# A change to a kernel

A Trainium2 kernel in raw Bass. Each change is traced through the code before it is run; then its result is given, and at the end why.

## The inputs

From the reference program:

~~~python
kernel_name = 'mk_gnn_ffn_d4_gnn_r16_9f5d5f'
~~~

The reference program's inputs, by name, type and shape:

~~~text
x: float32 [625, 768]
src: int32 [10000]
dst: int32 [10000]
edge_type_3: int32 [10000]
node_type_3: int32 [625]
L0_gnn_t: float32 []
L0_gnn_W1: float32 [768, 1536]
L0_gnn_b1: float32 [1536]
L0_gnn_bn_gamma: float32 [1536]
L0_gnn_bn_beta: float32 [1536]
L0_gnn_bn_mean: float32 [1536]
L0_gnn_bn_var: float32 [1536]
L0_gnn_W2: float32 [1536, 768]
L0_gnn_b2: float32 [768]
L0_ffn_gate_w: float32 [8, 768]
L0_ffn_w1: float32 [8, 768, 192]
L0_ffn_b1: float32 [8, 192]
L0_ffn_w2: float32 [8, 192, 768]
L0_ffn_b2: float32 [8, 768]
L1_gnn_W1: float32 [768, 768]
L1_gnn_b1: float32 [768]
L1_gnn_W2: float32 [768, 768]
L1_gnn_b2: float32 [768]
L1_ffn_router_w: float32 [8, 768]
L1_ffn_w1: float32 [8, 128, 768]
L1_ffn_w2: float32 [8, 768, 128]
L2_gnn_W1: float32 [1024, 768]
L2_gnn_att_src1: float32 [8, 128]
L2_gnn_att_dst1: float32 [8, 128]
L2_gnn_b1: float32 [1024]
L2_gnn_W2: float32 [768, 1024]
L2_gnn_att_src2: float32 [1, 768]
L2_gnn_att_dst2: float32 [1, 768]
L2_gnn_b2: float32 [768]
L2_ffn_slot_params: float32 [768, 8, 4]
L2_ffn_scale: float32 []
L2_ffn_W_down: float32 [8, 768, 96]
L2_ffn_b_down: float32 [8, 96]
L2_ffn_W_up: float32 [8, 96, 768]
L2_ffn_b_up: float32 [8, 768]
L3_gnn_node_emb: float32 [3, 128]
L3_gnn_w_rel1: float32 [3, 896, 896]
L3_gnn_w_root1: float32 [896, 896]
L3_gnn_b1: float32 [896]
L3_gnn_w_rel2: float32 [3, 896, 768]
L3_gnn_w_root2: float32 [896, 768]
L3_gnn_b2: float32 [768]
L3_gnn_w_rel3: float32 [3, 768, 768]
L3_gnn_w_root3: float32 [768, 768]
L3_gnn_b3: float32 [768]
L3_ffn_gate_w: float32 [8, 768]
L3_ffn_w1: float32 [8, 768, 192]
L3_ffn_b1: float32 [8, 192]
L3_ffn_w2: float32 [8, 192, 768]
L3_ffn_b2: float32 [8, 768]
~~~

## The kernel

This version passes the check below. Parts that the changes do not touch are left out, as marked.

~~~python
import numpy as np
import concourse.bass as bass
import concourse.mybir as mybir
from concourse.alu_op_type import AluOpType as ALU
from contextlib import ExitStack
f32, f32r = mybir.dt.float32, mybir.dt.float32r
bf16, i16, i32, u32 = mybir.dt.bfloat16, mybir.dt.int16, mybir.dt.int32, mybir.dt.uint32
ACT = mybir.ActivationFunctionType
AX = mybir.AxisListType
P = 128
NODES, D = 625, 768
NT, TN = 5, 125
NP = NODES + 1
CH = [(0, 314), (314, 312)]
KD = D // P
# ... lines 16 to 41 left out
TYPE_DIM = 128
D1 = D + TYPE_DIM
K1 = D1 // P
RELS = 3
EXPERTS = 8
HEADS, HEAD_DIM = 8, 128
SLOTS = 32
SLOT_H = 96
# ... lines 50 to 65 left out
CONSTS = 25
# ... lines 67 to 82 left out
FIRST_UNIT, at = {}, 0
# ... lines 84 to 86 left out
UNITS_A, UNITS_B = FIRST_UNIT["d", "g3a"], down_units("g3a")
UNITS = at
UNITS_C = UNITS - UNITS_A - UNITS_B
# ... lines 90 to 96 stand in the diff
def job_of(s, j):
    if s == "g0" and j < 6:
        return j % 3, j // 3
    return j // 2, j % 2
def half_tiles(c):
    first = [(0, 0), (0, 1), (1, 0), (1, 1)] if c == 0 else [(0, 0), (1, 0), (0, 1), (1, 1)]
    return first + [(2, 0), (2, 1), (3, 0), (4, 0), (3, 1), (4, 1)]
def plan_groups():
# ... lines 105 to 108 left out
    def add(label, idx, sem, value, held=False, b=None):
# ... lines 110 to 119 left out
    def turned_behind(label, sem, following, first=0, between=None):
        several(label, NT, sem, first)
# ... lines 122 to 124 left out
        for n in range(NT):
            add(label, NT + n, sem, first + NT + n + 1)
# ... lines 127 to 134 left out
    def several(label, n, sem, first=0, per=1):
        for i in range(n):
            add(label, i, sem, first + (i + 1) * per)
    def several_from(label, first, n, sem):
        for i in range(first, first + n):
            add(label, i, sem, i + 1)
    def sweep(label, before_last=()):
# ... lines 142 to 167 left out
    def pairs(label, first=0, n=2):
# ... lines 169 to 237 left out
    several("g2q_agg", 2 * NT, "g2_x")
    several("f2_xT", 2 * NT, "f2_xT_low")
    several("f2_logitsT", 2, "f2_logitsT_read")
# ... lines 241 to 248 stand in the diff
    several("R", R_DRAINS, "R_taken")
    for key, k in (("g3a", K1), ("g3b", K1), ("g3c", KD)):
        several(key + "_hT", 2 * NT, key + "_hT_low")
        several(key + "_root", 2 * NT, key + "_acc", 0)
# ... lines 253 to 265 left out
def families():
    table = {}
    def family(kind, totals):
        base = 0
# ... lines 270 to 292 left out
    for kind, n in (("routed", 1), ("routerT_read", 2), ("shifted", 1), ("exp", 1), ("probs", 1), ("combine", 4),
                    ("cT_pad", 1), ("combineT", NT), ("cpad_clear", 1)):
        family(kind, each("f0 f1 f3", n))
    family("bias_full", [("g0", 16), ("f0", 64), ("g1", 16), ("g1b", 16), ("g2", 16), ("f2", 16), ("g3a", 16),
                         ("g3b", 16), ("g3c", 16), ("f3", 64)])
# ... lines 298 to 309 stand in the diff
    family("nodes", each("g3b g3c", 2 * NT))
    family("acc", each("g3a g3b g3c", 2 * NT * FEEDS))
# ... lines 312 to 324 left out
def network(nc, x_in, edges_in, wa, wb, wc, cols_in, bias_in, rows_in, att_in, scalars_in, w_down_in,
            w_up_in, emb_in, types_in, w1_in, w2_in, heads_in, out):
    ctx = ExitStack()
    with ctx:
        sems = {}
        def S(event):
            name = FAMILY.get(event, (event, 0))[0]
            if name not in sems:
                sems[name] = ctx.enter_context(nc.semaphore(name))
            return sems[name]
        def E(event, count):
            return S(event), count + FAMILY.get(event, (event, 0))[1]
# ... lines 337 to 342 left out
        def region(nbytes):
            off = top[0]
# ... lines 345 to 348 left out
        def at_(name, shape, dt, off):
            return nc.alloc_sbuf_tensor_at(name, shape, dt, offset=off)
        def new(name, shape, dt=f32):
# ... lines 352 to 354 left out
        HT = region(2 * 12 * NP * 4)
        NM = region(2 * NT * D1 * 4)
# ... lines 357 to 362 left out
        xn = at_("xn", [TN, NT, D], f32, HT)
# ... lines 364 to 396 left out
        folded_2 = at_("folded_2", [P, HEADS, 64], f32r, HT + 8 * NP * 4 + 7520)
        w1_first = at_("w1_first", [P, 6, D], f32, XT + 15360)
        w2_rows = at_("w2_rows", [P, HEADS, D], f32, HT + 15360)
        att_2 = at_("att_2", [P, 2, D], f32, HT + 39936)
# ... lines 401 to 407 stand in the diff
        w_lo = new("w_lo", [P, RING, UNIT_WIDE], f32r)
        bias_off = region(D1 * 4)
        bias = at_("bias", [P, D1], f32, bias_off)
# ... lines 411 to 415 left out
        ident = new("ident", [P, P])
# ... lines 417 to 419 left out
        def nm_new(name, shape, dt):
            off = nm_at[0]
# ... lines 422 to 435 left out
        sp_tmp = at_("sp_tmp", [P, KD, SLOTS], f32, tmp_off)
        sp_hi = at_("sp_hi", [P, KD, SLOTS], f32r, tmp_off + 5984)
        sp_lo = at_("sp_lo", [P, KD, SLOTS], f32r, tmp_off + 6752)
# ... lines 439 to 445 left out
        t_col, slot_scale, tiny, rounder, unrounder = (sm(1) for _ in range(5))
# ... lines 447 to 456 left out
        no_edge, slot_sum, unoffset = sm(NT), sm(KD * 4), sm(1)
# ... lines 458 to 472 left out
                       [:, lead:].rearrange("p (t c) -> p t c", t=2) for i in range(2)]
        head_T = at_("head_T", [P, NODES], f32, ht_lo_off + 8 * NP * 4 + 4096 + 1632)
# ... lines 475 to 493 stand in the diff
        r_src = at_("r_src", [P, R_SLOTS, NODES], bf16, XT)
        r_dst = at_("r_dst", [P, R_SLOTS, NP], bf16, XT + up32(R_SLOTS * NODES * 2))
        r_fraction = at_("r_fraction", [TN, 2 + NT * NP], f32, HT + 17920 + NT * NP * 4 - 8)[:, 2:].rearrange(
# ... lines 497 to 515 left out
        def bank(label, i):
            return banks[WHERE[label, i][0]]
# ... lines 518 to 525 left out
        def col(name, i=None):
            a, b = COLS[name]
            return cols[:, a:b] if i is None else cols[:, a + i:a + i + 1]
        def await_group(engine, label, i):
            engine.wait_ge(*E("group_closed", CLOSED[label, i] + 1))
        def f(ap):
            return ap.bitcast(f32)
# ... lines 533 to 545 left out
        def _(sp):
            sp.dma_start(e_int[:], edges_in).then_inc(S("edges_loaded"), 16)
            for n in range(NT):
                sp.dma_start(x[:, n], x_in[n * P:(n + 1) * P]).then_inc(S(f"x_loaded{n}"), 16)
            sp.dma_start(cols[:], cols_in).then_inc(S("cols_loaded"), 16)
            def load(first, src, width):
                def body(u, q, k):
                    sp.wait_ge(*E("unit_split", u - RING + 1))
# ... lines 554 to 556 left out
            for k in range(RING):
                sp.dma_start(raw[:, k, 0:UNIT], wa[k]).then_inc(S(f"raw_full{k}"), 16)
            ring_units(sp, RING, UNITS_A - RING, load(0, wa, UNIT))
            sp.wait_ge(*E("g2_h2", 2 * NT))
            sp.wait_ge(*E("g2q_prob", NT))
# ... lines 562 to 568 stand in the diff
                at = slice(c * 384, (c + 1) * 384)
                for n in range(NT):
                    sp.wait_ge(*E("f3_x", NT * c + n + 1))
                    for a, b in ((0, 112), (112, TN)):
                        sp.dma_start(out[n * TN + a:n * TN + b, at], x[a:b, n, at]).then_inc(S("stored"), 16)
            sp.wait_ge(*E("stored", 16 * 4 * NT))
        @block.gpsimd
        def _(pool):
            pool.iota(iota[:], pattern=[[1, NP]], base=0, channel_multiplier=0).then_inc(S("consts"), 1)
            pool.iota(idx8[:, 0:8].bitcast(i32), pattern=[[1, 8]], base=0, channel_multiplier=0).then_inc(S("consts"), 1)
            pool.iota(idx8[:, 8:9].bitcast(i32), pattern=[[0, 1]], base=0, channel_multiplier=1).then_inc(S("consts"), 1)
# ... lines 580 to 583 left out
            pool.affine_select(out=ident[:], in_=ones, compare_op=ALU.is_equal, fill=0.0, base=0,
                               pattern=[[-1, P]], channel_multiplier=1).then_inc(S("consts"), 1)
            pool.affine_select(out=sel8[0:8, :].rearrange("p (e s) -> p e s", e=8),
                               in_=sel8[0:8, :].rearrange("p (e s) -> p e s", e=8), compare_op=ALU.is_equal,
                               fill=0.0, base=0, pattern=[[-1, 8], [0, 4]], channel_multiplier=1
                               ).then_inc(S("consts"), 1)
            made = 5
            for q in range(4):
                rows = slice(32 * q, 32 * q + 4)
                for kind, a, b, first in ((0, 0, P, True), (1, 0, 64, True), (1, 64, P, False), (2, 0, P, False)):
                    pool.wait_ge(*E("consts", made))
                    made += 1
                    pool.affine_select(out=pat[rows, kind, a:b], in_=ones[rows, a:b],
                                       compare_op=ALU.is_ge, fill=0.0, base=1 if first else -2,
                                       pattern=[[0, b - a]], channel_multiplier=-1 if first else 1
                                       ).then_inc(S("consts"), 1)
                rows = slice(32 * q, 32 * q + 32)
                pool.wait_ge(*E("consts", made))
                made += 1
                pool.affine_select(out=is_low[rows], in_=ones[rows, 0:1], compare_op=ALU.is_ge, fill=0.0, base=-4,
                                   pattern=[[0, 1]], channel_multiplier=1).then_inc(S("consts"), 1)
            pool.wait_ge(*E("consts", made))
            def split(width, before=0):
                def body(u, q, k):
# ... lines 608 to 610 left out
                    pool.tensor_tensor(w_hi[:, k, 0:width], raw[:, k, 0:width],
                                       ones[:, 0:1].to_broadcast([P, width]), ALU.mult).then_inc(S("unit_high"), 1)
                    pool.wait_ge(*E("unit_high", u + 1 - before))
                    pool.tensor_tensor(w_lo[:, k, 0:width], raw[:, k, 0:width], f(w_hi[:, k, 0:width]),
                                       ALU.subtract).then_inc(S("unit_split"), 1)
# ... lines 616 to 629 left out
            for i, u in enumerate(range(shared, after)):
# ... lines 631 to 633 left out
                pool.wait_ge(*E("unit_rounded", i + 1))
                pool.tensor_tensor(w_lo[:, k, 0:UNIT], raw[:, k, 0:UNIT], f(w_hi[:, k, 0:UNIT]),
                                   ALU.subtract).then_inc(S("unit_split"), 1)
            second = FIRST_UNIT["d", "g2b"]
            for u in range(after, second):
# ... lines 639 to 644 stand in the diff
        def _(act):
            def fill_bias(name, row, width):
                act.dma_start(bias[:, 0:width], bias_in[row:row + 1, 0:width].to_broadcast([P, width])
# ... lines 648 to 652 left out
            def root_of_variance(s):
                act.wait_ge(*E(s + "_var", 1))
                act.activation(rstd[0:TN], rstd[0:TN], ACT.Sqrt).then_inc(S(s + "_std"), 1)
            def tile_high(label, k, n):
                for i, (a, b) in ((2 * n, (0, 4)), (2 * n + 1, (4, k))):
                    await_group(act, label, i)
                    act.activation(xT_hi[:, a:b, n * TN:(n + 1) * TN],
                                   bank(label, i)[:, 0:(b - a) * TN].rearrange("p (k n) -> p k n", n=TN),
                                   ACT.Copy).then_inc(S(label + "_high"), 1)
# ... lines 662 to 664 left out
            def normal_rows(s):
                for n in range(NT + TURN_LAG):
                    if n < NT:
# ... lines 668 to 673 left out
                        if s == "g1":
                            act.wait_ge(*E("g1_xn", n + 1))
                            act.activation(nm_hi[:, n, 0:D], xn_g1[:, n], ACT.Copy).then_inc(S("g1_nodes_high"), 1)
                    if n >= TURN_LAG and s != "g1":
                        tile_high(s + "_xT", KD, n - TURN_LAG)
            def nodes_high(full, width, src, high, before=0):
                for n in range(NT):
                    act.wait_ge(*E(full, before + n + 1))
                    act.activation(nm_hi[:, n, 0:width], src[:, n, 0:width], ACT.Copy).then_inc(S(high), 1)
# ... lines 683 to 849 left out
            def shifts(layer, h):
                for i in range(4):
                    c0, cn = CH[i % 2]
                    await_group(act, layer + "_uvB", 4 * h + i)
                    act.activation(uB_of(layer, h)[:, i // 2, c0:c0 + cn], bank(layer + "_uvB", 4 * h + i)[0:TN, 0:cn],
                                   ACT.Copy).then_inc(S(layer + "_uvB_read"), 1)
            def powers(layer, h, s):
                made = NT * h + s
# ... lines 858 to 862 left out
                if made >= 3:
                    act.wait_ge(*E(layer + "_greater", made - 2))
# ... lines 865 to 867 left out
            for i in range(4 * NT):
# ... lines 869 to 883 left out
                for r in ROUNDED_AT.get(i, ()):
# ... lines 885 to 887 left out
                    act.activation(w_hi[:, u % RING, 0:UNIT], raw[:, u % RING, 0:UNIT], ACT.Copy
                                   ).then_inc(S("unit_rounded"), 1)
            def head_out(h):
                for i, (a, b) in enumerate(((0, 4), (4, NT))):
# ... lines 892 to 894 left out
                    act.activation(head_T[:, a * TN:b * TN], bank("g2p_outT", 2 * h + i)[:, 0:(b - a) * TN],
                                   ACT.Relu, bias=col("g2_b1", h)).then_inc(S("g2p_relu"), 1)
                act.wait_ge(*E("g2p_relu", 2 * h + 2))
                act.activation(hT_hi[:, h, 0:NODES], head_T[:], ACT.Copy).then_inc(S("g2p_high"), 1)
            powers("g2p", 1, NT - 1)
            for h in range(2, HEADS + 3):
                if h < HEADS:
                    shifts("g2p", h)
                    if h == 2:
                        shift_rows("g2p", 1)
                    for s in range(NT):
# ... lines 906 to 913 stand in the diff
                for n in range(NT):
                    await_group(act, "g2b", c * NT + n)
                    act.activation(h2_hi[:, n, 2 + c * 384:2 + (c + 1) * 384], bank("g2b", c * NT + n)[0:TN, 0:384],
                                   ACT.Copy).then_inc(S("g2_h2_high"), 1)
# ... lines 918 to 922 left out
            for s in range(NT + 2):
                if s < NT:
                    powers("g2q", 0, s)
                if s >= 2:
# ... lines 927 to 932 stand in the diff
                act.activation(spread[0:TN, n:n + 1], variance, ACT.Sqrt, scale=float(D))
                act.activation(rstd[0:TN, n:n + 1], variance, ACT.Sqrt, bias=ln_eps[0:TN]).then_inc(S("f2_std"), 1)
                act.wait_ge(*E("f2_centre", n + 1))
                act.activation(xn[:, n], x[0:TN, n], ACT.Identity, bias=centre[0:TN, n:n + 1],
# ... lines 937 to 941 left out
            for n in range(1, NT):
                tile_high("f2_xT", KD, n)
# ... lines 944 to 959 stand in the diff
            act.wait_ge(*E("g3_emb_low", NT))
            nodes_high("g3_xn", D1, acc, "g3a_nodes_high")
# ... lines 962 to 1010 left out
        def _(dve):
            done = [0]
            def link(ins):
                done[0] += 1
                ins.then_inc(S("dve_step"), 1)
                dve.wait_ge(*E("dve_step", done[0]))
            TT, TS, STT = dve.tensor_tensor, dve.tensor_scalar, dve.scalar_tensor_tensor
# ... lines 1018 to 1377 left out
            for j in range(2 * KD + 1):
                if j < 2 * KD:
                    (c0, cn), ft = CH[j // KD], j % KD
                    at, T, R = slice(c0, c0 + cn), tmp[:, j % 2, 0:cn], tmp[:, 2 + j % 2, 0:cn]
# ... lines 1382 to 1423 left out
            def fold_second(kind):
                dve.wait_ge(*E("w2_loaded", 32))
                for k in range(HEADS):
                    made = kind * HEADS + k
# ... lines 1428 to 1474 left out
            def greatest_score(layer, h, d):
                made = NT * h + d
# ... lines 1477 to 1514 left out
            def greater_branch(layer, h, s):
                pr, made = prob_of(layer, h), NT * h + s
                dve.wait_ge(*E(layer + "_powers", made + 1))
                STT(pr[:, s], pr[:, s], 3.0, lesser[:, made % 3], ALU.min, ALU.max).then_inc(S(layer + "_greater"), 1)
# ... lines 1519 to 1555 left out
            def head_mean(h):
# ... lines 1557 to 1562 left out
                for i, (a, b) in enumerate(parts):
                    await_group(dve, "g2p_agg", 2 * h + i)
                    TS(total[:, a:b], sums(i)[:, :, HEAD_DIM], 1e-16, None, ALU.add).then_inc(S("g2p_sum"), 1)
# ... lines 1566 to 1573 left out
            def head_low(h):
                dve.wait_ge(*E("g2p_high", h + 1))
                TT(hT_lo[:, h, 0:NODES], head_T[:], f(hT_hi[:, h, 0:NODES]), ALU.subtract).then_inc(S("g2p_low"), 1)
            for h in range(HEADS + 3):
# ... lines 1578 to 1581 left out
                if h == 3:
                    for half in (hT_hi, hT_lo):
                        dve.memset(f(half[:, 0:HEADS, NODES:NP]), 0.0).then_inc(S("hT_pads"), 1)
# ... lines 1585 to 1587 left out
            dve.wait_ge(*E("g2_bias_full", 16))
            add_bias("g2")
            await_group(dve, "g2p_outT", 2 * HEADS - 1)
# ... lines 1591 to 1610 stand in the diff
            shift_parts("g2q", 0, 1)
            def second_low(c):
                if c == 0:
# ... lines 1614 to 1617 left out
                for n in range(NT):
                    dve.wait_ge(*E("g2_h2_high", c * NT + n + 1))
                    TT(h2_lo[c][:, n, 2 - 2 * c:386 - 2 * c], bank("g2b", c * NT + n)[0:TN, 0:384],
                       f(h2_hi[:, n, 2 + c * 384:2 + (c + 1) * 384]), ALU.subtract).then_inc(S("g2_h2"), 1)
# ... lines 1622 to 1627 stand in the diff
                await_group(dve, "g2q_agg", i)
                if c == 0:
                    link(TS(total, bank("g2q_agg", i)[0:TN, 0:1], 1e-16, None, ALU.add))
                    link(dve.reciprocal(total, total))
                STT(x[0:TN, n, at], bank("g2q_agg", i)[0:TN, 2 - 2 * c:386 - 2 * c], total, x[0:TN, n, at],
                    ALU.mult, ALU.add).then_inc(S("g2_x"), 1)
# ... lines 1634 to 1639 stand in the diff
                dve.wait_ge(*E("f2_std", n + 1))
                r = rstd[0:TN, n:n + 1]
                link(STT(r, r, 1e-6, spread[0:TN, n:n + 1], ALU.mult, ALU.add))
                link(dve.reciprocal(r, r))
# ... lines 1644 to 1656 left out
            dve.tensor_copy(slot_logits[:].rearrange("p n s -> p (n s)"), bank("f2_logits", 0)[0:TN, 0:NT * SLOTS]
                            ).then_inc(S("f2_logits_read"), 1)
            dve.wait_ge(*E("f2_logits_read", 1))
# ... lines 1660 to 1680 stand in the diff
            def relation_hot(t):
                k = t % R_SLOTS
                if t >= R_SLOTS:
# ... lines 1684 to 1688 left out
                TS(r_src[0:TN, k], iota[:, 0:NODES], edge[:, 0, t:t + 1], None, ALU.is_equal).then_inc(S("R_hot"), 1)
                TS(r_dst[0:TN, k], iota[:, 0:NP], edge[:, 1, t:t + 1], r_value[:, 0, t:t + 1], ALU.is_equal, ALU.mult
                   ).then_inc(S("R_hot"), 1)
# ... lines 1692 to 1714 stand in the diff
                TT(x[0:TN, n, at], bank("f2_down", i)[0:TN, 0:384], x[0:TN, n, at], ALU.add).then_inc(S("f2_x"), 1)
            def settle_relations(d):
                taken, rounded_ = r_view(r_taken[:, d % R_RANKS], d), r_view(r_rounded[:, d % 3], d)
                whole, fraction = r_target(rel[:, 0], d), r_target(r_fraction, d)
                dve.wait_ge(*E("R_rounded", d + 1))
                if d < R_RANKS:
                    STT(fraction, rounded_, -ROUNDER, taken, ALU.add, ALU.subtract).then_inc(S("R_settled"), 1)
                    return
                STT(taken, rounded_, -ROUNDER, taken, ALU.add, ALU.subtract).then_inc(S("R_parts"), 1)
# ... lines 1724 to 1731 left out
            dve.wait_ge(*E("f2_x", 2 * NT))
            for t in range(R_SLOTS, ET):
# ... lines 1734 to 1748 left out
                for n in range(NT):
                    if i == 2 * NT + 3 + n:
                        TS(acc[:, n, 0:D], x[0:TN, n], moments[0:TN, 2 * n:2 * n + 1], rstd[0:TN, n:n + 1],
                           ALU.subtract, ALU.mult).then_inc(S("g3_xn"), 1)
                    if i == 2 * NT + 6 + n:
                        dve.wait_ge(*E("g3a_nodes_high", n + 1))
                        TT(nm_lo[:, n], acc[:, n], f(nm_hi[:, n]), ALU.subtract).then_inc(S("g3a_nodes_low"), 1)
# ... lines 1756 to 1765 left out
            for key, k, width in (("g3a", K1, 448), ("g3b", K1, 384), ("g3c", KD, 384)):
# ... lines 1767 to 1769 left out
                for i in range(2 * NT):
# ... lines 1771 to 1773 left out
                    TT(xT_lo[:, a:b, at], bank(key + "_hT", i)[:, 0:(b - a) * TN].rearrange("p (k n) -> p k n", n=TN),
                       f(xT_hi[:, a:b, at]), ALU.subtract).then_inc(S(key + "_hT_low"), 1)
# ... lines 1776 to 1829 left out
        def _(pe):
            def open_bank(label, i):
                b, user = WHERE[label, i]
                if user:
                    pe.wait_ge(*E(*user))
                return banks[b]
            closed = [0]
            def close(ins, label, i):
                assert CLOSED[label, i] == closed[0], (label, i)
                closed[0] += 1
                ins.then_inc(S("group_closed"), 1)
# ... lines 1841 to 1929 left out
            def count_edges(label, before_last=None):
                def step(span, t, k, first=False, last_tile=False):
# ... lines 1932 to 2231 left out
            pe.wait_ge(*E("slots_split", 1))
            pe.wait_ge(*E("f2_xT_pad", 2))
            for c, (c0, cn) in enumerate(CH):
# ... lines 2235 to 2239 left out
                close(last, "f2_logitsT", c)
            pe.wait_ge(*E("f2_logitsT_read", 2))
            dst = open_bank("f2_logits", 0)
            for n in range(NT):
# ... lines 2244 to 2250 stand in the diff
                                    ident[0:SLOTS, 0:SLOTS])
            close(last, "f2_dispatch", 0)
            pe.wait_ge(*E("f2_combine", 1))
            for i, (a, b) in enumerate(((0, 4), (4, NT))):
                dst = open_bank("f2_combineT", i)
                for n in range(a, b):
# ... lines 2257 to 2276 stand in the diff
                dst = open_bank("g3_emb", n)
# ... lines 2278 to 2299 stand in the diff
                pe.wait_ge(*E("R_hot", 2 * t + 2))
                for r, (s0, s1, wide) in enumerate(R_BANKS):
# ... lines 2302 to 2316 left out
            for key, k, ready in (("g3a", K1, "g3_xn"), ("g3b", K1, "g3b_nodes"), ("g3c", KD, "g3c_nodes")):
# ... lines 2318 to 2328 left out
                for r in range(RELS):
# ... lines 2330 to 2333 left out
                    first = 2 * k * r
                    down(key, f"{key}_rel{r}", xT_hi, xT_lo,
                         lambda t: pe.wait_ge(*E(key + "_low", first + 2 * t + 2)), feed=r + 1,
# ... lines 2337 to 2349 left out
def laid_out(i):
# ... lines 2351 to 2353 left out
    def tiles(v):
        return v.reshape(-1, P).T
# ... lines 2356 to 2367 left out
    def stream(seq):
        return np.concatenate([up_units(up[key]) if kind == "u" else down_slices(down[key], key) for kind, key in seq])
    def gate(w):
# ... lines 2371 to 2377 stand in the diff
         tiles(i["L2_gnn_b1"]), gate(i["L0_ffn_gate_w"]), gate(i["L1_ffn_router_w"]), gate(i["L3_ffn_gate_w"]),
         i["L2_ffn_slot_params"].reshape(KD, P, SLOTS).transpose(1, 0, 2).reshape(P, -1), b_down], axis=1)
# ... lines 2380 to 2412 left out
~~~

## The check

Each version is built for the chip and then run in the instruction-level simulator with its race detector on. The run must end, and the outputs must be finite and agree with the reference within bounds. A version can fail by a data race, a semaphore race, a deadlock, NaN or inf, wrong values, a read of memory that it has not written, or a refusal by the build. The simulator fills memory that was never written with NaN and refuses most reads of bytes that still belong to an earlier tile.

## Change 1, to the kernel above

~~~diff
--- before.py
+++ after.py
@@ -90,7 +90,7 @@
 COLS, at = {}, 0
 for name, n in [("bn_b1", 12), ("bn_gamma", 12), ("bn_beta", 12), ("bn_mean", 12), ("bn_var", 12),
                 ("f0_b1", 12), ("f3_b1", 12), ("g2_b1", 8), ("f0_gate", 48), ("f1_gate", 48),
-                ("f3_gate", 48), ("slots", KD * SLOTS), ("b_down", 8)]:
+                ("f3_gate", 48), ("slots", KD * SLOTS), ("b_down", KD)]:
     COLS[name] = (at, at + n)
     at += n
 NCOLS = at
@@ -241,8 +241,10 @@
     several("f2_logits", 1, "f2_logits_read")
     several("f2_dispatch", 1, "f2_dispatch_read")
     several("f2_combineT", 2, "f2_combineT_read")
-    several("f2_tilde", 1, "f2_tilde_read")
-    several("f2_hidden", 1, "f2_hidden_read")
+    several("f2_tilde", 2, "f2_tilde_read")
+    several("f2_tildeT", 1, "f2_tildeT_read")
+    several("f2_hidden", 2, "f2_hidden_read")
+    several("f2_hiddenT", 1, "f2_hiddenT_read")
     several("g3_emb", NT, "g3_emb_low")
     several("f2_up", 2, "f2_up_read")
     several("f2_down", 2 * NT, "f2_x")
@@ -298,12 +300,14 @@
     family("rows_clear", each("f0 f3", 1))
     base = 0
     for event, n in (("f2_logitsT_read", 2), ("f2_column_peak", 1), ("f2_logits_read", 1), ("f2_rows_shifted", 1),
-                     ("f2_combine", 1), ("f2_dispatchT", 1), ("f2_dispatch_read", 1), ("f2_combineT_read", 2),
-                     ("f2_tilde_read", 1), ("f2_diag_clear", 1), ("f2_hidden_read", 1), ("f2_up_read", 2)):
+                     ("f2_row_total", 1), ("f2_combine", 1), ("f2_dispatch_read", 1), ("f2_combineT_read", 2),
+                     ("f2_tilde_read", 2), ("f2_tildeT_read", 1), ("f2_hidden_read", 2), ("f2_hiddenT_read", 1),
+                     ("f2_masked", 1), ("f2_up_read", 2)):
         table[event] = ("slots_done", base)
         base += n
     base = 0
-    for event, n in (("g2_fold_copied", 2), ("g2_fold_high", 1), ("unit_rounded", 5)):
+    for event, n in (("g2_fold_copied", 2), ("g2_fold_high", 1), ("unit_rounded", 4), ("f2_column_exp", 1),
+                     ("f2_row_exp", 1), ("f2_combine_high", 4), ("f2_activated", 1), ("f2_up_high", 4)):
         table[event] = ("copied", base)
         base += n
     family("rows_split", each("f0 f3", 3))
@@ -401,7 +405,8 @@
         fold_junk = at_("fold_junk", [P, 2, D], f32, HT + 46080)
         lesser = at_("lesser", [TN, 3, NP], f32, HT + 8 * NP * 4)
         w_down = at_("w_down", [P, EXPERTS, KD, SLOT_H], f32, HT + 15360)
-        w_up = at_("w_up", [SLOT_H, EXPERTS, D], f32, HT + 15360 + 18432)
+        w_up = at_("w_up", [P, KD, D], f32, HT + 15360 + 18432)
+        own_slots = at_("own_slots", [P, KD, SLOTS], f32, NM + 34688)
         adj = new("adj", [TN, NT, NP], f32r)
         raw = new("raw", [P, RING, UNIT_WIDE])
         w_hi = new("w_hi", [P, RING, UNIT_WIDE], f32r)
@@ -475,19 +480,19 @@
         e_full = [at_(f"e_full{i}", [TN, D], f32, HT + 46080 + i * 3072) for i in range(2)]
         logits = at_("logits", [TN, NT, D], f32, HT + 15360)
         f2s = [NM]
-        def f2_new(name, shape):
+        def f2_new(name, shape, dt=f32):
             off = f2s[0]
             f2s[0] += up32(int(np.prod(shape[1:])) * 4)
-            assert f2s[0] <= NM + 2 * NT * D1 * 4
-            return at_(name, shape, f32, off)
+            assert f2s[0] <= NM + 34688
+            return at_(name, shape, dt, off)
         slot_logits = f2_new("slot_logits", [TN, NT, SLOTS])
         combine = f2_new("combine", [TN, NT, SLOTS])
         dispatch = f2_new("dispatch", [TN, NT, SLOTS])
-        logitsT, combineT = f2_new("logitsT", [SLOTS, NP]), f2_new("combineT", [SLOTS, NP])
-        tildeT = f2_new("tildeT", [P, KD, SLOTS])
-        slot_hidden = f2_new("slot_hidden", [SLOT_H, EXPERTS, 4])
-        hidden_diag = f2_new("hidden_diag", [SLOT_H, EXPERTS * 36])
-        slot_out = f2_new("slot_out", [SLOTS, D])
+        logitsT = f2_new("logitsT", [SLOTS, NP])
+        combine_K = f2_new("combine_K", [3 * SLOTS, NP], f32r)
+        tilde, tildeT = f2_new("tilde", [SLOTS, D]), f2_new("tildeT", [P, KD, SLOTS])
+        slot_hidden, hidden_T = f2_new("slot_hidden", [SLOTS, D]), f2_new("hidden_T", [P, KD, SLOTS])
+        slot_out_K = f2_new("slot_out_K", [3 * SLOTS, D], f32r)
         col_peak, col_sum = f2_new("col_peak", [TN, NT]), f2_new("col_sum", [TN, NT])
         row_peak, row_sum = f2_new("row_peak", [SLOTS, 1]), f2_new("row_sum", [SLOTS, 1])
         node_type_i = at_("node_type_i", [RELS, NODES], i32, tmp_off)
@@ -562,7 +567,8 @@
             for e in range(EXPERTS):
                 sp.dma_start(w_down[:, e], w_down_in[e].rearrange("(k p) h -> p k h", p=P)
                              ).then_inc(S("slot_weights"), 16)
-            sp.dma_start(w_up[:], w_up_in.rearrange("e h d -> h e d")).then_inc(S("slot_weights"), 16)
+            sp.dma_start(w_up[:], w_up_in.rearrange("e h d -> (e h) d").rearrange("(j p) d -> p j d", p=P)
+                         ).then_inc(S("slot_weights"), 16)
             ring_units(sp, UNITS_A, UNITS_B, load(UNITS_A, wb, UNIT_WIDE))
             ring_units(sp, UNITS_A + UNITS_B, UNITS_C, load(UNITS_A + UNITS_B, wc, UNIT))
             for c in range(2):
@@ -639,6 +645,16 @@
                 split(UNIT, n_shared)(u, u // RING, u % RING)
             pool.wait_ge(*E("g2p_prob", len(PARTS) * HEADS))
             ring_units(pool, second, UNITS_A - second, split(UNIT, n_shared))
+            pool.memset(own_slots[:], 1.0).then_inc(S("consts"), 1)
+            made += 1
+            for base, step in ((0, 1), (SLOT_H - 1, -1)):
+                pool.wait_ge(*E("consts", made))
+                made += 1
+                pool.affine_select(out=own_slots[:].rearrange("p j (e s) -> p j e s", s=4),
+                                   in_=own_slots[:].rearrange("p j (e s) -> p j e s", s=4), compare_op=ALU.is_ge,
+                                   fill=0.0, base=base, pattern=[[step * P, KD], [-step * SLOT_H, EXPERTS], [0, 4]],
+                                   channel_multiplier=step).then_inc(S("consts"), 1)
+            pool.wait_ge(*E("f2_x", 2 * NT))
             ring_units(pool, UNITS_A, UNITS_B, split(UNIT_WIDE, n_shared))
             ring_units(pool, UNITS_A + UNITS_B, UNITS_C, split(UNIT, n_shared))
         @block.scalar
@@ -906,8 +922,6 @@
                         powers("g2p", h, s)
                 if h >= 3:
                     head_out(h - 3)
-            act.wait_ge(*E("slots_squared", 1))
-            act.activation(slot_sum, slot_sum, ACT.Sqrt).then_inc(S("slots_norm"), 1)
             act.wait_ge(*E("g2_bias_used", 1))
             act.dma_start(bias8[0:8, :], rows_in[24:32, :]).then_inc(S("f2_bias_full"), 16)
             def second_rows(c):
@@ -927,6 +941,8 @@
                     act.wait_ge(*E("last_full", s - 1))
                     act.activation(last_hi[:, s - 2], prob[0][:, s - 2], ACT.Copy).then_inc(S("last_high"), 1)
             second_rows(1)
+            act.wait_ge(*E("slots_squared", 1))
+            act.activation(slot_sum, slot_sum, ACT.Sqrt).then_inc(S("slots_norm"), 1)
             def unit_rows(n):
                 variance = moments[0:TN, 2 * n + 1:2 * n + 2]
                 act.wait_ge(*E("f2_aggregated", n + 1))
@@ -944,16 +960,26 @@
             act.wait_ge(*E("slots_split", 1))
             act.dma_start(node_type_i[:], types_in.to_broadcast([RELS, NODES])).then_inc(S("types_loaded"), 16)
             act.dma_start(emb[:], emb_in).then_inc(S("emb_loaded"), 16)
-            act.wait_ge(*E("f2_rows_shifted", 1))
-            act.activation(combine[:], combine[:], ACT.Exp).then_inc(S("f2_row_exp"), 1)
             act.wait_ge(*E("f2_column_peak", 1))
             await_group(act, "f2_logits", 0)
             act.activation(logitsT[:, 0:NODES], logitsT[:, 0:NODES], ACT.Exp, bias=row_peak[:],
                            accum_out=row_sum[:]).then_inc(S("f2_column_exp"), 1)
-            act.wait_ge(*E("f2_hidden_read", 1))
-            act.wait_ge(*E("f2_diag_clear", 1))
-            act.activation(hidden_diag[:].rearrange("p (e s) -> p e s", s=36)[:, :, 0:4], slot_hidden[:], ACT.Gelu
-                           ).then_inc(S("f2_diag"), 1)
+            act.wait_ge(*E("f2_rows_shifted", 1))
+            act.activation(combine[:], combine[:], ACT.Exp).then_inc(S("f2_row_exp"), 1)
+            for i, (a, b) in enumerate(((0, 4), (4, NT))):
+                await_group(act, "f2_combineT", i)
+                for first in (0, SLOTS):
+                    act.activation(combine_K[first:first + SLOTS, a * TN:b * TN],
+                                   bank("f2_combineT", i)[0:SLOTS, 0:(b - a) * TN], ACT.Copy
+                                   ).then_inc(S("f2_combine_high"), 1)
+            act.wait_ge(*E("f2_hiddenT_read", 1))
+            act.activation(hidden_T[:], hidden_T[:], ACT.Gelu).then_inc(S("f2_activated"), 1)
+            for c in range(2):
+                at = slice(c * 384, (c + 1) * 384)
+                await_group(act, "f2_up", c)
+                for first in (0, 2 * SLOTS):
+                    act.activation(slot_out_K[first:first + SLOTS, at], bank("f2_up", c)[0:SLOTS, 0:384], ACT.Copy
+                                   ).then_inc(S("f2_up_high"), 1)
             act.wait_ge(*E("f2_up_read", 2))
             fill_bias("g3a_bias_full", 4, D1)
             root_of_variance("g3")
@@ -1591,20 +1617,22 @@
             def kp(t):
                 return t.rearrange("d (k p) -> d k p", k=KD)
             slots = col("slots").rearrange("d (k n p) -> d k n p", k=KD, n=EXPERTS)
-            link(TT(sp_tmp[:], col("slots").rearrange("d (k s) -> d k s", k=KD),
-                    col("slots").rearrange("d (k s) -> d k s", k=KD), ALU.mult))
-            dve.tensor_reduce(kp(slot_sum), sp_tmp[:].rearrange("d k (n p) -> d k p n", n=EXPERTS), AX.X, ALU.add
-                              ).then_inc(S("slots_squared"), 1)
-            dve.wait_ge(*E("slots_norm", 1))
-            link(TS(slot_sum, slot_sum, 1e-6, None, ALU.add))
-            link(dve.reciprocal(slot_sum, slot_sum))
-            for n in range(EXPERTS):
-                last = TT(sp_tmp[:].rearrange("d k (n p) -> d k n p", n=EXPERTS)[:, :, n], slots[:, :, n],
-                          kp(slot_sum), ALU.mult)
-            link(last)
-            link(TS(sp_tmp[:], sp_tmp[:], slot_scale, None, ALU.mult))
-            link(dve.tensor_copy(sp_hi[:], sp_tmp[:]))
-            TT(sp_lo[:], sp_tmp[:], f(sp_hi[:]), ALU.subtract).then_inc(S("slots_split"), 1)
+            def slot_squares():
+                link(TT(sp_tmp[:], col("slots").rearrange("d (k s) -> d k s", k=KD),
+                        col("slots").rearrange("d (k s) -> d k s", k=KD), ALU.mult))
+                dve.tensor_reduce(kp(slot_sum), sp_tmp[:].rearrange("d k (n p) -> d k p n", n=EXPERTS), AX.X, ALU.add
+                                  ).then_inc(S("slots_squared"), 1)
+            def slot_parts():
+                dve.wait_ge(*E("slots_norm", 1))
+                link(TS(slot_sum, slot_sum, 1e-6, None, ALU.add))
+                link(dve.reciprocal(slot_sum, slot_sum))
+                for n in range(EXPERTS):
+                    last = TT(sp_tmp[:].rearrange("d k (n p) -> d k n p", n=EXPERTS)[:, :, n], slots[:, :, n],
+                              kp(slot_sum), ALU.mult)
+                link(last)
+                link(TS(sp_tmp[:], sp_tmp[:], slot_scale, None, ALU.mult))
+                link(dve.tensor_copy(sp_hi[:], sp_tmp[:]))
+                TT(sp_lo[:], sp_tmp[:], f(sp_hi[:]), ALU.subtract).then_inc(S("slots_split"), 1)
             rows_low("g2q")
             score_columns("g2q")
             greatest_scores("g2q", 0)
@@ -1622,6 +1650,7 @@
             second_low(0)
             weights_of_last()
             second_low(1)
+            slot_squares()
             for i in range(2 * NT):
                 n, c = i % NT, i // NT
                 at, total = slice(c * 384, (c + 1) * 384), sum8[0:TN, n:n + 1]
@@ -1634,6 +1663,8 @@
                 dve.wait_ge(*E("g2_x", i + 1))
                 if c == 0:
                     node_stats(n, 0)
+                    if n == 1:
+                        slot_parts()
                     continue
                 measure("f2", n)
                 dve.wait_ge(*E("f2_aggregated", n + 1))
@@ -1660,21 +1691,29 @@
             link(dve.tensor_reduce(col_peak[:], slot_logits[:], AX.X, ALU.max))
             TT(combine[:], slot_logits[:], col_peak[:].unsqueeze(2).to_broadcast([TN, NT, SLOTS]), ALU.subtract
                ).then_inc(S("f2_rows_shifted"), 1)
+            dve.wait_ge(*E("f2_column_exp", 1))
+            dve.reciprocal(row_sum[:], row_sum[:]).then_inc(S("f2_row_total"), 1)
             dve.wait_ge(*E("f2_row_exp", 1))
             link(dve.tensor_reduce(col_sum[:], combine[:], AX.X, ALU.add))
             link(dve.reciprocal(col_sum[:], col_sum[:]))
             TT(combine[:], combine[:], col_sum[:].unsqueeze(2).to_broadcast([TN, NT, SLOTS]), ALU.mult
                ).then_inc(S("f2_combine"), 1)
-            dve.wait_ge(*E("f2_column_exp", 1))
-            link(dve.reciprocal(row_sum[:], row_sum[:]))
-            TS(logitsT[:, 0:NODES], logitsT[:, 0:NODES], row_sum[:], None, ALU.mult).then_inc(S("f2_dispatchT"), 1)
             await_group(dve, "f2_dispatch", 0)
             dve.tensor_copy(dispatch[:].rearrange("p n s -> p (n s)"), bank("f2_dispatch", 0)[0:TN, 0:NT * SLOTS]
                             ).then_inc(S("f2_dispatch_read"), 1)
             for i, (a, b) in enumerate(((0, 4), (4, NT))):
-                await_group(dve, "f2_combineT", i)
-                dve.tensor_copy(combineT[:, a * TN:b * TN], bank("f2_combineT", i)[0:SLOTS, 0:(b - a) * TN]
-                                ).then_inc(S("f2_combineT_read"), 1)
+                dve.wait_ge(*E("f2_combine_high", 2 * i + 2))
+                at = slice(a * TN, b * TN)
+                TT(combine_K[2 * SLOTS:3 * SLOTS, at], bank("f2_combineT", i)[0:SLOTS, 0:(b - a) * TN],
+                   f(combine_K[0:SLOTS, at]), ALU.subtract).then_inc(S("f2_combineT_read"), 1)
+            dve.wait_ge(*E("f2_row_total", 1))
+            for c in range(2):
+                await_group(dve, "f2_tilde", c)
+                TS(tilde[:, c * 384:(c + 1) * 384], bank("f2_tilde", c)[0:SLOTS, 0:384], row_sum[:], None, ALU.mult
+                   ).then_inc(S("f2_tilde_read"), 1)
+            await_group(dve, "f2_tildeT", 0)
+            dve.tensor_copy(tildeT[:].rearrange("p k s -> p (k s)"), bank("f2_tildeT", 0)[:, 0:KD * SLOTS]
+                            ).then_inc(S("f2_tildeT_read"), 1)
             TS(r_value[:, 0], edge[:, 2], 0.0, None, ALU.is_equal)
             link(TS(r_value[:, 1], edge[:, 2], 1.0, FRACTION, ALU.is_equal, ALU.mult))
             link(TT(r_value[:, 0], r_value[:, 0], r_value[:, 1], ALU.add))
@@ -1692,23 +1731,26 @@
             dve.memset(r_zeros[:], 0.0).then_inc(S("R_zeros"), 1)
             for t in range(R_SLOTS):
                 relation_hot(t)
-            await_group(dve, "f2_tilde", 0)
-            dve.tensor_copy(tildeT[:].rearrange("p k s -> p (k s)"), bank("f2_tilde", 0)[:, 0:KD * SLOTS]
-                            ).then_inc(S("f2_tilde_read"), 1)
-            dve.memset(hidden_diag[:], 0.0).then_inc(S("f2_diag_clear"), 1)
             dve.wait_ge(*E("types_loaded", 16))
             TS(type_hot[:], node_type_i[:], rel_index[0:RELS], None, ALU.is_equal).then_inc(S("type_hot"), 1)
-            await_group(dve, "f2_hidden", 0)
-            TT(slot_hidden[:], bank("f2_hidden", 0)[0:SLOT_H, 0:SLOTS].rearrange("p (e s) -> p e s", s=4),
-               col("b_down")[0:SLOT_H].unsqueeze(2).to_broadcast([SLOT_H, 8, 4]), ALU.add
-               ).then_inc(S("f2_hidden_read"), 1)
+            for c in range(2):
+                await_group(dve, "f2_hidden", c)
+                dve.tensor_copy(slot_hidden[:, c * 384:(c + 1) * 384], bank("f2_hidden", c)[0:SLOTS, 0:384]
+                                ).then_inc(S("f2_hidden_read"), 1)
+            await_group(dve, "f2_hiddenT", 0)
+            TT(hidden_T[:], bank("f2_hiddenT", 0)[:, 0:KD * SLOTS].rearrange("p (j s) -> p j s", s=SLOTS),
+               col("b_down").unsqueeze(2).to_broadcast([P, KD, SLOTS]), ALU.add).then_inc(S("f2_hiddenT_read"), 1)
+            dve.wait_ge(*E("consts", CONSTS + 3))
+            dve.wait_ge(*E("f2_activated", 1))
+            TT(hidden_T[:], hidden_T[:], own_slots[:], ALU.mult).then_inc(S("f2_masked"), 1)
             for n in range(NT):
                 await_group(dve, "g3_emb", n)
                 dve.tensor_copy(acc[:, n, D:D1], bank("g3_emb", n)[0:TN, 0:TYPE_DIM]).then_inc(S("g3_emb_low"), 1)
             for c in range(2):
-                await_group(dve, "f2_up", c)
-                dve.tensor_copy(slot_out[:, c * 384:(c + 1) * 384], bank("f2_up", c)[0:SLOTS, 0:384]
-                                ).then_inc(S("f2_up_read"), 1)
+                dve.wait_ge(*E("f2_up_high", 2 * c + 2))
+                at = slice(c * 384, (c + 1) * 384)
+                TT(slot_out_K[SLOTS:2 * SLOTS, at], bank("f2_up", c)[0:SLOTS, 0:384], f(slot_out_K[0:SLOTS, at]),
+                   ALU.subtract).then_inc(S("f2_up_read"), 1)
             for i in range(2 * NT):
                 n, at = i % NT, slice(i // NT * 384, (i // NT + 1) * 384)
                 await_group(dve, "f2_down", i)
@@ -2244,7 +2286,7 @@
                 last = pe.transpose(dst[0:TN, n * SLOTS:(n + 1) * SLOTS], logitsT[:, n * TN:(n + 1) * TN],
                                     ident[0:SLOTS, 0:SLOTS])
             close(last, "f2_logits", 0)
-            pe.wait_ge(*E("f2_dispatchT", 1))
+            pe.wait_ge(*E("f2_column_exp", 1))
             dst = open_bank("f2_dispatch", 0)
             for n in range(NT):
                 last = pe.transpose(dst[0:TN, n * SLOTS:(n + 1) * SLOTS], logitsT[:, n * TN:(n + 1) * TN],
@@ -2257,20 +2299,30 @@
                     last = pe.transpose(dst[0:SLOTS, (n - a) * TN:(n - a + 1) * TN], combine[:, n], ident[0:TN, 0:TN])
                 close(last, "f2_combineT", i)
             pe.wait_ge(*E("f2_dispatch_read", 1))
-            dst = open_bank("f2_tilde", 0)
-            for k in range(KD):
+            for c in range(2):
+                dst = open_bank("f2_tilde", c)
                 for n in range(NT):
-                    last = pe.matmul(dst[:, k * SLOTS:(k + 1) * SLOTS], xn[:, n, k * P:(k + 1) * P], dispatch[:, n],
+                    last = pe.matmul(dst[0:SLOTS, 0:384], dispatch[:, n], xn[:, n, c * 384:(c + 1) * 384],
                                      start=n == 0, stop=n == NT - 1)
-            close(last, "f2_tilde", 0)
+                close(last, "f2_tilde", c)
+            def slots_turned(label, src, ready):
+                dst = open_bank(label, 0)
+                for j in range(KD):
+                    if j in (0, KD // 2):
+                        pe.wait_ge(*E(ready, 1 if j == 0 else 2))
+                    last = pe.transpose(dst[:, j * SLOTS:(j + 1) * SLOTS], src[:, j * P:(j + 1) * P],
+                                        ident[0:SLOTS, 0:SLOTS])
+                close(last, label, 0)
+            slots_turned("f2_tildeT", tilde, "f2_tilde_read")
             pe.wait_ge(*E("slot_weights", 16 * (EXPERTS + 1)))
-            pe.wait_ge(*E("f2_tilde_read", 1))
-            dst = open_bank("f2_hidden", 0)
-            for e in range(EXPERTS):
+            pe.wait_ge(*E("f2_tildeT_read", 1))
+            for c in range(2):
+                dst = open_bank("f2_hidden", c)
                 for k in range(KD):
-                    last = pe.matmul(dst[0:SLOT_H, 4 * e:4 * e + 4], w_down[:, e, k], tildeT[:, k, 4 * e:4 * e + 4],
-                                     start=k == 0, stop=k == KD - 1)
-            close(last, "f2_hidden", 0)
+                    last = pe.matmul(dst[0:SLOTS, 0:384].rearrange("p (e h) -> p e h", h=SLOT_H), tildeT[:, k],
+                                     w_down[:, 4 * c:4 * c + 4, k], start=k == 0, stop=k == KD - 1)
+                close(last, "f2_hidden", c)
+            slots_turned("f2_hiddenT", slot_hidden, "f2_hidden_read")
             pe.wait_ge(*E("type_hot", 1))
             pe.wait_ge(*E("emb_loaded", 16))
             for n in range(NT):
@@ -2278,22 +2330,21 @@
                 close(pe.matmul(dst[0:TN, 0:TYPE_DIM], type_hot[:, n * TN:(n + 1) * TN], emb[:], start=True, stop=True),
                       "g3_emb", n)
             pe.wait_ge(*E("f2_bias_full", 16))
-            pe.wait_ge(*E("f2_diag", 1))
+            pe.wait_ge(*E("f2_masked", 1))
             for c in range(2):
                 at = slice(c * 384, (c + 1) * 384)
                 dst = open_bank("f2_up", c)
                 pe.matmul(dst[0:SLOTS, 0:384], sel8[0:8, :], bias8[0:8, at], start=True, stop=False)
-                for e in range(EXPERTS):
-                    last = pe.matmul(dst[0:SLOTS, 0:384], hidden_diag[:, 32 * e:32 * e + 32], w_up[:, e, at],
-                                     start=False, stop=e == EXPERTS - 1)
+                for j in range(KD):
+                    last = pe.matmul(dst[0:SLOTS, 0:384], hidden_T[:, j], w_up[:, j, at], start=False, stop=j == KD - 1)
                 close(last, "f2_up", c)
             pe.wait_ge(*E("f2_up_read", 2))
             pe.wait_ge(*E("f2_combineT_read", 2))
             for c in range(2):
                 for n in range(NT):
                     dst = open_bank("f2_down", c * NT + n)
-                    close(pe.matmul(dst[0:TN, 0:384], combineT[:, n * TN:(n + 1) * TN],
-                                    slot_out[:, c * 384:(c + 1) * 384], start=True, stop=True), "f2_down", c * NT + n)
+                    close(pe.matmul(dst[0:TN, 0:384], combine_K[:, n * TN:(n + 1) * TN],
+                                    slot_out_K[:, c * 384:(c + 1) * 384], start=True, stop=True), "f2_down", c * NT + n)
             pe.wait_ge(*E("R_zeros", 1))
             for t in range(ET):
                 k = t % R_SLOTS
@@ -2371,7 +2422,7 @@
         return w.T.reshape(KD, P, EXPERTS).transpose(1, 0, 2).reshape(P, -1)
     def rows_of_tiles(v):
         return np.concatenate([v.reshape(NT, TN, -1), np.zeros((NT, P - TN, v.shape[1]), v.dtype)], axis=1).reshape(NT * P, -1)
-    b_down = np.concatenate([i["L2_ffn_b_down"].T, np.zeros((P - SLOT_H, EXPERTS), np.float32)])
+    b_down = tiles(i["L2_ffn_b_down"].reshape(-1))
     cols = np.concatenate(
         [tiles(i["L0_gnn_b1"]), tiles(i["L0_gnn_bn_gamma"]), tiles(i["L0_gnn_bn_beta"]), tiles(i["L0_gnn_bn_mean"]),
          tiles(i["L0_gnn_bn_var"]), tiles(i["L0_ffn_b1"].reshape(-1)), tiles(i["L3_ffn_b1"].reshape(-1)),
~~~

### Trace

1. The hunks in order:
   - `b_down` takes KD=6 columns.
   - The PSUM plan gets f2_tilde 2, tildeT 1, hidden 2 and hiddenT 1.
   - Family `slots_done` is reordered. Family `copied` is extended and `unit_rounded` goes from 5 to 4.
   - `w_up` becomes [P,6,768]; `own_slots` is new at NM+34688.
   - The f2 buffers are re-cut, with `combine_K` and `slot_out_K` in f32r.
   - The SP load of w_up is rearranged.
   - Pool builds `own_slots` and waits for f2_x.
   - ACT moves `slots_norm`, swaps the two Exps, and adds high copies, an in-place Gelu and up copies.
   - DVE splits the slot work into two functions and adds tilde, hidden, mask and low parts.
   - PE has new tilde, transpose, hidden, up and down groups.
   - The host packs b_down flat.

2. Does `slots_done` follow its increments? The DVE order in the code is logitsT_read 2, column_peak, logits_read, rows_shifted, row_total, combine, dispatch_read, combineT_read 2, tilde_read 2, tildeT_read, hidden_read 2, hiddenT_read, masked, up_read 2. The table has the same order and counts. All increments sit on DVE, so each threshold belongs to one instruction.

3. `copied`: the bases are g2_fold 0..3, unit_rounded 3, column_exp 7, row_exp 8, combine_high 9, activated 13, up_high 14. ACT issues column_exp, row_exp, four copies, Gelu, four copies, which matches. The count of 4 for `unit_rounded` depends on `ROUNDED_AT` and `range(shared, after)`, both left out. The old 5 was the last entry, so it set no base. The printed lines show no contradiction, but this number now matters.

4. Is there a cycle in the softmax part? ACT needs column_peak and closed f2_logits, then overwrites logitsT in place; PE's transposes of it have closed by then. DVE signals rows_shifted, then waits column_exp, which needs only earlier items. ACT's row Exp waits rows_shifted, already issued. DVE then waits row_exp and signals combine. PE's dispatch waits column_exp, and combineT waits combine. No edge points backwards.

5. Normalisation: dispatch now holds raw exponentials. `tilde` is [32 slots, 384] times `row_sum`, one value per slot partition. The reciprocal signals `f2_row_total`, and `dve.wait_ge(*E("f2_row_total", 1))` stands before the use. The scale commutes with the node sum, so the value is unchanged.

6. Shapes on PE:
   - tilde: stationary [125,32], moving [125,384], start at n=0.
   - `slots_turned`: j=0 waits 1, j=3 starts at column 384 and waits 2. The last, j=5, writes columns 160..191. The first half is complete before j=0..2.
   - hidden: moving `w_down[:, 4c:4c+4, k]` is [128,4,96] against output [32,4,96], 384 fp32 = 1536 bytes, inside a 2 KiB bank. For c=1 it covers experts 4..7.

7. Do hidden rows and w_up agree? Column 96e+h after the transpose is r=128j+p. `(e h) d` then `(j p) d` gives the same r. `tiles(b_down.reshape(-1))` gives [128,6] with that r, and COLS has 6. All 128 partitions are written by the DMA, and the wait is still 16·9 for nine DMAs.

8. Mask: the first select keeps 128j+p-96e >= 0, the second 95-p-128j+96e >= 0. For r=96, e=0 gives -1 and is cleared; e=1 gives 95 and stays. For j=5, p=127, r=767: e=7 gives 95 and 0, kept. Slots are (e s), as in sel8. Counts: `made` is 5+20=25=CONSTS; memset makes 26, a wait of 26 precedes the first select, 27 the second, which makes 28. DVE waits CONSTS+3=28.

9. Space: f2 buffers take 640·3, 2528, 2528, 3072, 768, 3072, 768, 3072 = 17728 plus small ones, below 34688. `own_slots` ends at 34688+768=35456, below 35840. Pool writes it before its wait for f2_x, perhaps while an NM tile of g2 is live. The `nm_new` sizes are left out, so no overlap is shown. Later, nm_lo[4] (32256..35840) is written by DVE after f2_x, behind its mask read. w_up ends at HT+52224, earlier than before (58368). Its new partitions 96..127 lie over hT tiles that already had full-partition neighbours such as w_down; the g2_h2 and g2q_prob waits stand in front of it.

10. Split product: combine_K is hi, hi, lo; slot_out_K is hi, lo, hi. The K=96 matmul therefore gives hi·hi + hi·lo + lo·hi. Partition bases 0, 32 and 64 each cover one quadrant. Columns 0..624 are written, and n=4 reads 500..624, so the unwritten column 625 is not touched. DVE subtracts one PSUM input and one SBUF input, within the one-PSUM-input rule of the Trainium skill's PSUM page.

11. Can ACT and DVE meet in one bank? The same page says that even two reads collide. DVE waits `2 * i + 2` of combine_high, so both ACT copies of bank i are complete. While DVE reads i=0, ACT may read i=1. If the planner put both in one bank, group 1's opening would wait for combineT_read 1. The up banks have the same form. PE reuse waits on DVE's read, which follows ACT's.

12. In-place Gelu: ACT waits hiddenT_read, DVE waits activated, PE waits masked. That chain covers each same-buffer hazard across engines.

13. Moved slot norm: ACT's Sqrt comes after second_rows(1), and DVE's slot_squares after second_low(1), which needs those rows. DVE then reaches `slot_parts()` at i=1 and waits slots_norm, whose ACT predecessors need nothing later from DVE. sp_tmp is recomputed from `cols`. ACT's types DMA onto tmp_off still waits slots_split. Other users of tmp at that time are left out.

14. Pool's wait for f2_x: PE's f2_down uses no ring units, and the mask is finished before that wait. g3a, which needs UNITS_B, follows. SP has issued the slot weights before those loads. The hold costs time but makes no cycle.

15. PE group order is tilde, tildeT, hidden, hiddenT, emb, up, down, the same as the plan, so the `CLOSED` assertion holds. DVE's mask precedes the emb reads and needs no emb group.

16. No fault follows from the printed lines. The riskiest new access is the early write of `own_slots` in NM, with the base of `copied` next. For the mask, `dve.wait_ge(*E("consts", CONSTS + 3))` closes the read side. The forecast is a pass, with the rest of the doubt on the left-out NM layout and rounded-unit count.

Verdict before the run: it passes the check (chance of passing: 77 in 100).

### Result

The version passed the check. It also gave the right result on a Trainium2 chip.

## Why change 1 passed

A near version deadlocked:

~~~text
DeadlockException: Deadlock detected!
simulate(): machine quiescent with 20 timeline(s) still parked — deadlock:
  core 0 I-11156: parked on SemWait { wait: SyncWait { sync_type: semaphore, id: 172, ant_name: Some("rows_high"), wait_mode: sem_ge_imm, wait_value: Some(4), wait_reg: None }, receive_overhead_ns: 12 }
  core 0 I-1720: parked on SemWait { wait: SyncWait { sync_type: semaphore, id: 179, ant_name: Some("slots_squared"), wait_mode: sem_ge_imm, wait_value: Some(1), wait_reg: None }, receive_overhead_ns: 8 }
[cut]
~~~

From that version to this one:

~~~diff
--- before.py
+++ after.py
@@ -923,6 +923,4 @@
                 if h >= 3:
                     head_out(h - 3)
-            act.wait_ge(*E("slots_squared", 1))
-            act.activation(slot_sum, slot_sum, ACT.Sqrt).then_inc(S("slots_norm"), 1)
             act.wait_ge(*E("g2_bias_used", 1))
             act.dma_start(bias8[0:8, :], rows_in[24:32, :]).then_inc(S("f2_bias_full"), 16)
@@ -944,4 +942,6 @@
                     act.activation(last_hi[:, s - 2], prob[0][:, s - 2], ACT.Copy).then_inc(S("last_high"), 1)
             second_rows(1)
+            act.wait_ge(*E("slots_squared", 1))
+            act.activation(slot_sum, slot_sum, ACT.Sqrt).then_inc(S("slots_norm"), 1)
             def unit_rows(n):
                 variance = moments[0:TN, 2 * n + 1:2 * n + 2]
~~~

The place most easily broken is the ACT/DVE handshake around the slot norm. DVE now calls `slot_squares()` only after `rows_low("g2q")`, `second_low(0)`, `weights_of_last()` and `second_low(1)`. The last of these waits for `g2_h2_high`, which ACT raises in `second_rows`. ACT must therefore not wait for `slots_squared` before producing those rows. `act.wait_ge(*E("slots_squared", 1))` now stands behind `second_rows(1)`, so DVE can reach its squares. DVE then takes `slots_norm` in `slot_parts()` at `n == 1`, after ACT's Sqrt.

The near version differs only in that pair's place: in front of `act.dma_start(bias8[0:8, :], ...)` and `second_rows`. One instruction is parked on `slots_squared` at 1, which only that ACT wait asks for. Another is parked on `rows_high` at 4. That is likely PE waiting for the `g2q` high rows, which ACT would make later; those lines are left out. Even without them the printed order closes a cycle: ACT waits for squares, the squares wait for `second_low`, and `second_low` waits for `second_rows` on the parked ACT. The rule comes from the code: each engine's waits run in its program order, and no wait may need, even through another engine, something that stands behind it on its own engine.

The trace in hindsight. The forecast was right. Step 13 decides it: it places the Sqrt after `second_rows(1)`, `slot_squares()` after `second_low(1)`, and finds no later DVE need. It did not say what the old place would have caused, and step 16 ranked `own_slots` and the base of `copied` as riskier. Steps 3, 9 and 13 rested on left-out lines: the number of rounded units, the NM layout, and other users of the temporary buffer. The pass settles in the simulator that 4 for `unit_rounded` works and that the early write of `own_slots` and the reuse of the temporary raise no fault. On the chip, the correct result is one observation and proves no ordering.

To carry over. When one side of a two-engine handshake is moved later in its engine's program, list what that engine now waits for before signalling, and check that the partner's wait stands behind everything it must produce for those waits.
